# A change to a kernel

A Trainium2 kernel in raw Bass. Each change is traced through the code before it is run; then its result is given, and at the end why.

## The inputs

From the reference program:

~~~python
kernel_name = 'mk_xattn_ffn_d4_seqx_r4_92bfa8'
~~~

The reference program's inputs, by name, type and shape:

~~~text
x: float32 [16, 128, 256]
ctx_1024: float32 [16, 128, 256]
mask_1x1xSxS2_bk0: bool [1, 1, 128, 128]
L0_xattn_Wq: float32 [256, 256]
L0_xattn_bq: float32 [256]
L0_xattn_Wk: float32 [256, 256]
L0_xattn_bk: float32 [256]
L0_xattn_Wv: float32 [256, 256]
L0_xattn_bv: float32 [256]
L0_xattn_Wo: float32 [256, 256]
L0_xattn_bo: float32 [256]
L0_ffn_clip_x: float32 [1]
L0_ffn_clip_down: float32 [1]
L0_ffn_w_gate: float32 [704, 256]
L0_ffn_w_up: float32 [704, 256]
L0_ffn_w_down: float32 [256, 704]
L1_xattn_Wq: float32 [256, 256]
L1_xattn_bq: float32 [256]
L1_xattn_Wk: float32 [256, 256]
L1_xattn_bk: float32 [256]
L1_xattn_Wv: float32 [256, 256]
L1_xattn_bv: float32 [256]
L1_xattn_Wo: float32 [256, 256]
L1_xattn_bo: float32 [256]
L1_ffn_w1: float32 [1024, 256]
L1_ffn_b1: float32 [1024]
L1_ffn_w2: float32 [256, 1024]
L1_ffn_b2: float32 [256]
L2_xattn_Wq: float32 [256, 256]
L2_xattn_bq: float32 [256]
L2_xattn_Wk: float32 [256, 256]
L2_xattn_bk: float32 [256]
L2_xattn_Wv: float32 [256, 256]
L2_xattn_bv: float32 [256]
L2_xattn_Wo: float32 [256, 256]
L2_xattn_bo: float32 [256]
L2_ffn_wi: float32 [1024, 256]
L2_ffn_bi: float32 [1024]
L2_ffn_wo: float32 [256, 1024]
L2_ffn_bo: float32 [256]
L2_ffn_lora_A: float32 [8, 16, 256]
L2_ffn_lora_B: float32 [8, 1024, 16]
L2_ffn_gate_w: float32 [8, 256]
L2_ffn_gate_b: float32 [8]
L3_xattn_q_w: float32 [256, 256]
L3_xattn_k_w: float32 [256, 256]
L3_xattn_norm_w: float32 [256]
L3_xattn_gate_w: float32 [256, 256]
L3_xattn_gate_b: float32 [256]
L3_ffn_Wq: float32 [4, 256, 256]
L3_ffn_bq: float32 [4, 256]
L3_ffn_Wk: float32 [4, 256, 256]
L3_ffn_bk: float32 [4, 256]
L3_ffn_Wv: float32 [4, 256, 256]
L3_ffn_bv: float32 [4, 256]
L3_ffn_Wg1: float32 [256, 128]
L3_ffn_bg1: float32 [128]
L3_ffn_Wg2: float32 [128, 4]
L3_ffn_bg2: float32 [4]
L3_ffn_Wo: float32 [256, 256]
L3_ffn_bo: float32 [256]
~~~

## The kernel

This version passes the check below. Parts that the changes do not touch are left out, as marked.

~~~python
from contextlib import ExitStack
import concourse.bass as bass
from concourse import mybir
F32 = mybir.dt.float32
BF16 = mybir.dt.bfloat16
U8 = mybir.dt.uint8
I32 = mybir.dt.int32
ALU = mybir.AluOpType
ACT = mybir.ActivationFunctionType
AX = mybir.AxisListType
P = 128
NB = 16
D = 256
DC = D // P
NH = 16
DH = D // NH
# ... lines 17 to 19 left out
NS = 2
TURNS = NB // NS
BANK = 512
LN_EPS = 1e-5
# ... lines 24 to 29 left out
class Section:
    def __init__(self, nc, name):
        self.nc, self.name, self.ctx, self.sems = nc, name, ExitStack(), []
    def __enter__(self):
        return self
    def sb(self, name, shape, dt=F32):
        return self.ctx.enter_context(self.nc.sbuf_tensor(f"{self.name}_{name}", shape, dt))
    def ps(self, name, shape, dt=F32):
        return self.ctx.enter_context(self.nc.psum_tensor(f"{self.name}_{name}", shape, dt))
    def sem(self, name):
        s = self.nc.alloc_semaphore(f"{self.name}_{name}")
        self.sems.append(s)
        return s
    def per_stream(self, name):
        return [self.sem(f"{name}{s}") for s in range(NS)]
# ... lines 45 to 52 left out
def arrived(eng, g, *groups):
    for what in groups:
        eng.wait_ge(g.loaded[what], 16 * g.counts[what])
# ... lines 56 to 59 left out
class Turned:
    def __init__(self, sec, banks, lots):
        self.banks, self.lots = banks, lots
        self.ps, self.sb = sec.sem("turned_ps"), sec.sem("turned_sb")
    def tensor(self, pe, ident):
        for n, (sources, _) in enumerate(self.lots):
            if n >= 2:
                pe.wait_ge(self.sb, n - 1)
            for m, src in enumerate(sources):
                rows, cols = src.shape[0], src.shape[1]
                mm = pe.transpose(self.banks[n % 2][0:cols, m * P:m * P + rows], src, ident[0:rows, 0:rows])
            mm.then_inc(self.ps, 1)
    def scalar(self, act):
        for n, (sources, dst) in enumerate(self.lots):
            act.wait_ge(self.ps, n + 1)
            rows = sources[0].shape[0]
            ps = self.banks[n % 2][:, :].rearrange("p (m r) -> p m r", r=P)
            act.copy(dst, ps[:, 0:len(sources), 0:rows]).then_inc(self.sb, 1)
    def wait(self, eng):
        eng.wait_ge(self.sb, len(self.lots))
# ... lines 80 to 114 stand in the diff
class Rsqrt:
    STEPS = 12
    def __init__(self, sec, name, width):
        self.v, self.t, self.y = (sec.sb(f"{name}_{n}", [P, width]) for n in ("v", "t", "y"))
        self.u = sec.sb(f"{name}_u", [P, width])
        self.j = sec.sb(f"{name}_j", [P, width], I32)
        self.s = sec.sem(f"{name}_step")
    def vector(self, dve, src, scale, eps, i):
        n = Rsqrt.STEPS * (i - 1)
        def link(k, ins):
            ins.then_inc(self.s, 1)
            dve.wait_ge(self.s, n + k)
# ... lines 127 to 135 left out
class Pair:
    def __init__(self, first, v):
        self.first, self.v = first, v
        self.pair = bass.ds(first, NS)
# ... lines 140 to 153 left out
def setup(nc, g, a, loads):
    sec = Section(nc, "setup")
    with sec:
        ctx_nat = sec.sb("ctx_nat", [P, NB, D])
        banks = banks_of(sec)
        s_const, s_zero = sec.sem("const"), sec.sem("zero")
        s_ps, s_sb = sec.sem("ctx_ps"), sec.sem("ctx_sb")
        s_ctx, s_two = sec.sem("ctx_in"), sec.sem("two_heads")
        flat = [banks[s][n] for n in range(4) for s in range(NS)]
        with sec.block() as block:
# ... lines 164 to 173 left out
            def _(pool):
# ... lines 175 to 178 left out
                pool.affine_select(out=g.ident[:, :], in_=g.ident[:, :], compare_op=ALU.not_equal, fill=1.0,
                                   base=0, pattern=[[-1, P]], channel_multiplier=1).then_inc(s_const, 1)
# ... lines 181 to 183 left out
                pool.affine_select(out=g.hmask[:, :], in_=g.hmask[:, :], compare_op=ALU.is_ge, fill=0.0,
                                   base=DH - 1, pattern=[[DH, HC]], channel_multiplier=-1).then_inc(s_const, 1)
                pool.affine_select(out=g.causal[:, 0, :], in_=g.causal[:, 0, :], compare_op=ALU.is_ge, fill=-BIG,
                                   base=0, pattern=[[-1, P]], channel_multiplier=1).then_inc(s_const, 1)
            @block.vector
            def _(dve):
                dve.memset(g.eps[:, :], LN_EPS).then_inc(s_const, 1)
                dve.memset(g.onesP[:, :], 1.0).then_inc(s_const, 1)
                dve.memset(g.magic[:, :], MAGIC).then_inc(s_const, 1)
# ... lines 193 to 195 left out
                dve.wait_ge(s_const, 6)
                dve.tensor_copy(g.identb[:, :], g.ident[:, :])
                dve.tensor_reduce(g.minus_quarter[:, :], g.hmask[:, :].rearrange("p (j a) -> p a j", a=2), AX.X,
                                  ALU.add).then_inc(s_two, 1)
                dve.wait_ge(s_two, 1)
                dve.tensor_scalar(g.minus_quarter[:, :], g.minus_quarter[:, :], -(DH ** -0.5), None, ALU.mult)
                for n in range(1, NB, 2):
# ... lines 203 to 207 left out
                    dve.tensor_copy(g.ctxT[:, n, :, :], flat[n % 8][:, 0:D]
# ... lines 209 to 211 left out
            @block.scalar
            def _(act):
                for n in range(0, NB, 2):
# ... lines 215 to 220 stand in the diff
                for n in range(NB):
                    if n % 4 == 0:
                        pe.wait_ge(s_ctx, 16 * NB // 4)
                    if n == 8:
                        pe.wait_ge(s_sb, 8)
                    for c in range(DC):
                        mm = pe.transpose(flat[n % 8][:, c * P:c * P + P], ctx_nat[:, n, c * P:c * P + P],
                                          g.ident[:, :])
                    mm.then_inc(s_ps, 1)
class Seq:
    def __init__(self, b, s, v, nth, earlier):
        self.b, self.s, self.v, self.nth, self.earlier = b, s, v, nth, earlier
class FixedStep:
    def __init__(self, b, count):
        self.b, self.count = b, count
    def at(self, k):
        b = self.b + k
        if not 0 <= b < self.count:
            return None
        return Seq(b, b % 2, b // 2 + 1, lambda t: NQ * (b // 2) + 1 + t, lambda n: self.at(k - n))
class LoopStep:
    def __init__(self, eng, i, odd, known):
        self.eng, self.i, self.odd, self.known = eng, i, odd, known
# ... lines 244 to 249 left out
    def at(self, k):
        n = self.odd + k
        half = n // 2
        return Seq(2 * self.i + n, n % 2, self.snap(1, half + 1), lambda t: self.snap(NQ, NQ * half + 1 + t),
                   lambda m: self.at(k - m))
def sweep(eng, step, ahead=2, behind=2, count=NB):
    first = max(ahead, behind + 1)
    last = count - first
    for b in range(-ahead, first):
        step(FixedStep(b, count))
    with eng.Fori(1, (last - first) // 2 + 1) as i:
        known = {}
        for odd in range(first - 2, first):
            step(LoopStep(eng, i, odd, known))
    for b in range(last, count + behind):
        step(FixedStep(b, count))
PLAIN, PRUNED, MASKED, MIXED = range(4)
NJ = 4
COPIES = {PLAIN: "vvav", PRUNED: "aaaa", MASKED: "vvav", MIXED: "vvav"}
# ... lines 269 to 277 stand in the diff
        two = lambda ap: ap.rearrange("p (c t) -> p c t", c=DC)
        OT, RT, Y = two(G[:, 0:D]), two(G[:, D:2 * D]), G[:, 0:D]
        by_two = lambda ap: ap.rearrange("p (j a e) -> p j a e", a=2, e=DH)
        sbs = lambda nm, shape, dt=F32: [sec.sb(f"{nm}{s}", shape, dt) for s in range(2)]
        xT, ctxT, qT, kT = (sbs(n, [P, DC, P]) for n in ("xT", "ctxT", "qT", "kT"))
# ... lines 283 to 289 left out
        (s_ctx, s_xT_ps, s_xT, s_q_ps, s_k_ps, s_v_ps, s_q, s_k, s_v, s_kbd, s_sc, s_mx, s_ex, s_tp,
         s_or, s_rl, s_rlb, s_rT, s_on, s_y, s_bo, s_x) = (sec.per_stream(n) for n in (
             "ctx_loaded", "xT_ps", "xT", "q_ps", "k_ps", "v_ps", "q", "k", "v", "kbd", "scores", "max",
# ... lines 293 to 299 stand in the diff
            cst, cst2 = sbs("cst", [P, P]), sbs("cst2", [P, P])
            m8 = sbs("m8", [P, 2, 8])
            s_rlz, s_cs, s_ct, s_m1, s_r1, s_m2, s_fill, s_r2, s_keep, s_kT, s_vp = (
                sec.per_stream(n) for n in ("recip_spread", "colsums", "colsums_kept",
                                            "least8", "drop8", "least16", "fill", "drop13", "keep", "keepT_ps",
                                            "v_pruned"))
            CS, KT = F[:, 0:P], G[:, 0:P]
# ... lines 307 to 309 left out
        SETS = 4 if pruned else 2
        if kind == MIXED:
            mix = sbs("mix", [P, g.mixw])
            s_share, s_mixed = ([sec.per_stream(f"{nm}{n}_") for n in range(2)] for nm in ("share", "mixed"))
            lots = (slice(0, g.mixed_at["Wv"]), slice(g.mixed_at["Wv"], g.mixw))
        def weights(s):
            if kind != MIXED:
                return w
            m = mix[s]
            q = {n: m[:, at:at + DC * D].rearrange("p (c n) -> p c n", c=DC) for n, at in g.mixed_at.items()
                 if n[0] == "W"}
            at = g.mixed_at
            q.update(bq=m[:, at["bq"]:at["bq"] + DC], bk=m[:, at["bk"]:at["bk"] + DC], bv=m[:, at["bv"]:at["bv"] + D])
            return q
        kv = xT if kind == MIXED else ctxT
        def copied(eng, q, j):
            eng.wait_ge(s_tp[q.s], q.nth(j))
            out, src = prT[q.s][:, j, :, :], T[j % 2][:, :].rearrange("p (h k) -> p h k", h=2 * DC)
            if COPIES[kind][j] == "a":
                eng.copy(out, src).then_inc(s_pt[j][q.s], 1)
            else:
                eng.tensor_copy(out, src).then_inc(s_pt[j][q.s], 1)
        with sec.block() as block:
            @block.sync
            def _(sp):
                def step(st):
                    new, cur = st.at(2), st.at(0)
                    if new:
                        if cur:
                            sp.wait_ge(s_v_ps[cur.s], cur.v)
                        sp.dma_start(ctxT[new.s][:, :, :], g.ctxT[:, new.b, :, :]).then_inc(s_ctx[new.s], 16)
                if kind != MIXED and not later:
                    sweep(sp, step)
                elif later:
                    share = -(-len(later) // NB)
                    for b in range(-2, NB - 2):
                        step(FixedStep(b, NB))
                        for dst, src, what in later[(b + 2) * share:(b + 3) * share]:
                            sp.dma_start(dst, src, allow_slow_non_contiguous=True).then_inc(g.loaded[what], 16)
            @block.gpsimd
            def _(pool):
                arrived(pool, g, *needs)
                for s in range(2):
                    pool.memset(padded[s][:, :, :, :], 0.0).then_inc(s_set, 1)
                    if pruned:
                        pool.memset(rlz[s][:, :, :], 0.0).then_inc(s_set, 1)
                def step(st):
# ... lines 357 to 364 left out
                    if nxt:
                        s = nxt.s
                        pool.wait_ge(s_k[s], nxt.v)
# ... lines 368 to 372 left out
                    if new:
                        pool.wait_ge(ln.s_xn[new.s], new.v)
                        pool.tensor_tensor(g.x[:, new.b, :], g.x[:, new.b, :], w["bo"], ALU.add
                                           ).then_inc(s_bo[new.s], 1)
                sweep(pool, step)
# ... lines 378 to 387 stand in the diff
                    if before:
# ... lines 389 to 397 stand in the diff
                            mm = pe.matmul(F[:, m * P:m * P + P], W[:, c, m * P:m * P + P], inp[:, c, :],
                                           start=(c == 0), stop=(c == DC - 1))
                    return mm
                def project_k(q, new, prev):
                    if new:
                        pe.wait_ge(s_xT[new.s], new.v)
# ... lines 404 to 407 left out
                    if kind == MIXED:
                        pe.wait_ge(s_mixed[0][q.s], q.v)
                        pe.wait_ge(s_xT[q.s], q.v)
                    else:
                        pe.wait_ge(s_ctx[q.s], 16 * q.v)
                    project(weights(q.s)["Wk"], kv[q.s]).then_inc(s_k_ps[q.s], 1)
                def project_q(q):
                    pe.wait_ge(s_k[q.s], q.v)
                    pe.wait_ge(s_xT[q.s], q.v)
                    project(weights(q.s)["Wq"], xT[q.s]).then_inc(s_q_ps[q.s], 1)
                def project_v(q):
# ... lines 419 to 424 left out
                    mm.then_inc(s_v_ps[q.s], 1)
# ... lines 426 to 484 left out
                def turn_kept(q):
# ... lines 486 to 489 left out
                    pe.transpose(KT, cst2[q.s][:, :], g.ident[:, :]).then_inc(s_kT[q.s], 1)
                def step(st):
# ... lines 492 to 510 left out
                    else:
# ... lines 512 to 517 left out
                        piece(cur, turn_probs, 0)
                        piece(nxt, project_q)
                        piece(cur, turn_probs, 1)
# ... lines 521 to 532 stand in the diff
                    if before:
                        act.wait_ge(s_tp[before.s], before.nth(j))
                    if before and pruned:
                        act.wait_ge(s_cs[before.s], before.v)
                    for h in range(2 * DC):
                        ex = act.activation(pr[q.s][:, j, h, :], S[j][:, h * P:h * P + P], ACT.Exp,
                                            bias=nm[q.s][:, j, h:h + 1], scale=-1.0,
                                            accum_out=ls[q.s][:, j, h // 2, h % 2:h % 2 + 1])
                    ex.then_inc(s_ex[q.s], 1)
# ... lines 542 to 547 stand in the diff
                def share(q, n):
                    if n == 0 and q.earlier(2):
                        act.wait_ge(s_v[q.earlier(2).s], q.earlier(2).v)
                    first = act.value_load(g.chosen[0:1, q.b, 0:1], min_val=0, max_val=3)
                    act.activation(mix[q.s][:, lots[n]], g.experts[:, first, lots[n]], ACT.Copy,
                                   scale=g.gates[:, q.b, 0, :]).then_inc(s_share[n][q.s], 1)
                def step(st):
                    cur, prev, nxt, new, last = st.at(0), st.at(-1), st.at(1), st.at(2), st.at(-LAG)
# ... lines 556 to 572 left out
                    if kind == MIXED:
                        piece(new, share, 1)
                    piece(cur, exp, 2)
# ... lines 576 to 587 stand in the diff
                                      ALU.min).then_inc(s_mx[q.s], 1)
                def row_factors(q):
                    s = q.s
                    dve.wait_ge(s_ex[s], q.nth(NJ - 1))
                    if pruned:
                        dve.reciprocal(rlz[s][:, :, 0:100:33], ls[s][:, :, :, :].rearrange("p j c a -> p j (c a)")
                                       ).then_inc(s_rlz[s], 1)
                    dve.reciprocal(rl[s][:, :, :, :].rearrange("p c j a -> p j c a"), ls[s][:, :, :, :]
                                   ).then_inc(s_rl[s], 1)
                def add_k(q):
                    dve.wait_ge(s_k_ps[q.s], q.v)
                    dve.tensor_tensor(kT[q.s][:, :, :], two(F[:, 0:D]),
                                      weights(q.s)["bk"].unsqueeze(2).to_broadcast([P, DC, P]), ALU.add
                                      ).then_inc(s_k[q.s], 1)
                def add_q(q):
                    dve.wait_ge(s_q_ps[q.s], q.v)
# ... lines 604 to 616 stand in the diff
                    dve.tensor_scalar(cst[q.s][:, ::-1], CS, -1.0, None, ALU.mult).then_inc(s_ct[q.s], 1)
                def drop_eight(q):
                    s = q.s
# ... lines 620 to 628 left out
                def drop_rest(q):
# ... lines 630 to 632 left out
                    dve.tensor_scalar(m8[s][:, 1, NDROP - 8:8], m8[s][:, 1, NDROP - 8:8], 0.0, -BIG,
                                      ALU.mult, ALU.add).then_inc(s_fill[s], 1)
# ... lines 635 to 640 left out
                def keep_values(q):
                    s = q.s
                    dve.wait_ge(s_kT[s], q.v)
                    kept = KT.rearrange("p (j x) -> p j x", x=32)
                    for c in range(DC):
                        ins = dve.tensor_tensor(vp[s][:, c * NJ:c * NJ + NJ, 0:4:3, :],
# ... lines 647 to 649 left out
                    ins.then_inc(s_vp[s], 1)
# ... lines 651 to 667 left out
                def step(st):
# ... lines 669 to 693 left out
                    else:
# ... lines 695 to 701 left out
                        if kind == MIXED:
# ... lines 703 to 705 left out
                        piece(nxt, add_q)
                        mine(cur, 1)
                        if kind == MIXED:
                            piece(new, more, 1)
                        piece(last, add_out)
# ... lines 711 to 717 stand in the diff
TG = 4
NG = NB // TG
def rounded(eng, out, tmp, src, scalar, sem, n, clip=None):
    lo, hi = clip or (-128.0, 127.0)
    eng.tensor_scalar(tmp, src, scalar, MAGIC, ALU.mult, ALU.add).then_inc(sem, 1)
    eng.wait_ge(sem, n + 1)
    eng.tensor_scalar(tmp, tmp, MAGIC + hi, MAGIC + lo, ALU.min, ALU.max).then_inc(sem, 1)
    eng.wait_ge(sem, n + 2)
    eng.tensor_scalar(out, tmp, MAGIC, None, ALU.subtract).then_inc(sem, 1)
    eng.wait_ge(sem, n + 3)
class GlobalMax:
    def __init__(self, sec, name, bank):
        self.ps, self.one = bank, sec.sb(f"{name}_one", [1, 1])
        self.s_row, self.s_one, self.s_all = sec.sem(f"{name}_row"), sec.sem(f"{name}_one"), sec.sem(f"{name}_all")
    def tensor(self, pe, g, col, s_col, n):
        pe.wait_ge(s_col, n)
        pe.transpose(self.ps[0:1, 0:P], col, g.ident[:, :]).then_inc(self.s_row, 1)
        pe.wait_ge(self.s_one, 1)
        pe.matmul(self.ps[:, P:P + 1], g.onesP[0:1, :], self.one[:, :], start=True, stop=True
                  ).then_inc(self.s_all, 1)
# ... lines 738 to 742 left out
def fake_quant_ffn(nc, g, w):
    sec = Section(nc, "L0f")
    with sec:
        ln = LayerNorm(sec, g)
# ... lines 747 to 756 left out
        s_sc, s_w, s_iw, s_w2, s_amax, s_col, s_xq = (sec.sem(n) for n in (
# ... lines 758 to 760 left out
        with ExitStack() as early:
            xn_all = early.enter_context(nc.sbuf_tensor("L0f_xn_all", [P, NB, D], F32))
            lots = [([w[n][:, f + m, c * P:c * P + P] for m in range(3)], wT[n][:, c, f * P:(f + 3) * P])
# ... lines 764 to 767 left out
            with sec.block() as block:
# ... lines 769 to 793 left out
                def _(act):
# ... lines 795 to 801 left out
                    for n, name in enumerate(("gate", "up", "down")):
                        act.wait_ge(s_iw, n + 1)
                        for f in range(w[name].shape[1]):
                            row = w[name][:, f, :]
                            ins = act.activation(row, row, ACT.Identity, bias=g.magic[:, 0:1],
# ... lines 807 to 816 left out
                def _(dve):
# ... lines 818 to 830 left out
                    with dve.Fori(1, NG + 1) as i:
                        for m in range(TG):
                            b = TG * i - TG + m
                            xn = dve.tensor_scalar(xn_all[:, b, :], g.x[:, b, :], ln.mv[:, b, 0:1],
# ... lines 835 to 910 left out
        with sec.block() as block:
            @block.scalar
            def _(act):
                def step(old, cur, nxt):
                    for s in range(NS):
                        if nxt:
                            hb = h[:, :, bass.ts(nxt.b(s), P)]
                            act.activation(hb, hb, ACT.Identity, bias=g.magic[:, 0:1], scale=act_scale[:, 7:8]
                                           ).then_inc(s_hr[s], 1)
                    for s in range(NS):
                        if cur:
                            act.wait_ge(s_hc[s], cur.v)
                            if old:
                                act.wait_ge(s_y[s], old.v)
# ... lines 925 to 930 stand in the diff
                    if nxt:
                        for s in range(NS):
# ... lines 933 to 936 left out
                    if old:
# ... lines 938 to 941 left out
                        for s in range(NS):
                            b = old.b(s)
                            dve.wait_ge(s_yt[s], old.v)
                            dve.tensor_tensor(g.x[:, b, :], yt[:, s, :], g.x[:, b, :], ALU.add).then_inc(s_x[s], 1)
# ... lines 946 to 963 left out
def bitlinear_ffn(nc, g, w):
    sec = Section(nc, "L1f")
    F = 1024
    FC = F // P
    with sec:
        ln = LayerNorm(sec, g)
# ... lines 970 to 991 left out
        with ExitStack() as early:
            wq = [early.enter_context(nc.sbuf_tensor(f"L1f_w{n}q", [P, 8, D] if n == 0 else [P, DC, F], BF16))
                  for n in range(2)]
            flat = T2[0] + T2[1] + H[0]
            lots = [([wq[0][:, f + m, c * P:c * P + P] for m in range(4)],
# ... lines 997 to 1000 left out
            s_t_ps, s_t_sb = sec.sem("turned_ps"), sec.sem("turned_sb")
            with sec.block() as block:
# ... lines 1003 to 1021 left out
                def _(dve):
# ... lines 1023 to 1032 left out
                    for n in range(2):
                        src = w[f"w{n + 1}"]
                        rounded(dve, wq[n][:, :, :], src, src, winv[:, n:n + 1], s_wst, 2 + 3 * n, (-1.0, 1.0))
                        dve.memset(g.pad[0:1, n:n + 1], 0.0).then_inc(s_wq, 1)
        with sec.block() as block:
# ... lines 1038 to 1048 left out
            def _(act):
                ln.scalar_start(act)
                act.activation(warm[:, :], g.eps[:, :], ACT.Gelu)
                def step(old, cur, nxt):
# ... lines 1053 to 1068 left out
                    if nxt:
                        for s in range(NS):
                            act.wait_ge(s_qT_ps[0][s], nxt.v)
                            act.activation(xqT[s][:, :, :], XT[s].rearrange("p (c t) -> p c t", c=DC),
                                           ACT.Identity, bias=g.nmagic[:, 0:1]).then_inc(s_qT[0][s], 1)
# ... lines 1074 to 1078 left out
                    if old:
                        for s in range(NS):
                            act.wait_ge(s_qT_ps[1][s], old.v)
                            for m in range(2):
                                cp = act.activation(hqT[s][:, 4 * m:4 * m + 4, :],
                                                    T2[s][m][:, :].rearrange("p (c t) -> p c t", c=4),
# ... lines 1085 to 1090 stand in the diff
                ln.vector_start(dve)
                dve.tensor_tensor(ms[:, :], ln.mv[:, :, 1], ln.rstd[:, :, 0], ALU.mult).then_inc(s_ms, 1)
                dve.wait_ge(s_ms, 1)
                dve.tensor_tensor(ms[:, :], ms[:, :], ln.rstd[:, :, 0], ALU.mult).then_inc(s_ms, 1)
                dve.wait_ge(s_ms, 2)
                r0 = rs0.vector(dve, ms[:, :], 1.0, 1e-5, 1)
                def factors(k, r, v):
# ... lines 1098 to 1103 left out
                    dve.reciprocal(fac[:, k, :], t).then_inc(s_f3[k], 1)
# ... lines 1105 to 1107 left out
                def take_h(q, s):
                    for m in range(2):
                        dve.wait_ge(s_h_ps[s][m], q.v)
                        dve.scalar_tensor_tensor(out=hp[s][:, m * BANK:(m + 1) * BANK], in0=H[s][m][:, :],
                                                 scalar=deq[:, 0, s:s + 1], in1=w["b1"][:, m * BANK:(m + 1) * BANK],
                                                 op0=ALU.mult, op1=ALU.add).then_inc(s_h[s][m], 1)
                def step(old, cur, nxt):
                    if nxt:
                        for s in range(NS):
                            ln.vector_norm(dve, s, nxt.b(s))
                        for s in range(NS):
                            dve.wait_ge(ln.s_xn[s], nxt.v)
# ... lines 1120 to 1193 left out
class TopTwo:
    STEPS = 11
    def __init__(self, sec, name, rows, groups, n):
        self.shape = [rows, groups, n]
        self.m, self.f = (sec.sb(f"{name}_{k}", [rows, 2, groups]) for k in ("m", "f"))
        self.c, self.d, self.one = (sec.sb(f"{name}_{k}", [rows, 2, groups, n]) for k in ("c", "d", "one"))
        self.rest = sec.sb(f"{name}_rest", self.shape)
        self.s = sec.sem(f"{name}_step")
    def vector(self, dve, g, lg, v):
        n, shape = TopTwo.STEPS * (v - 1), self.shape
        def link(k, ins):
            ins.then_inc(self.s, 1)
            dve.wait_ge(self.s, n + k)
        order = g.order[0:shape[0], 0:shape[2]].unsqueeze(1).to_broadcast(shape)
        src = lg
        for k in range(2):
# ... lines 1210 to 1215 left out
            if k == 0:
                link(6, dve.scalar_tensor_tensor(out=self.rest[:, :, :], in0=one, scalar=-BIG, in1=lg, op0=ALU.mult,
                                                 op1=ALU.add))
                src = self.rest[:, :, :]
def lora_ffn(nc, g, w):
    sec = Section(nc, "L2f")
    E, R, F = 8, 16, 1024
    FC = F // P
    with sec:
        ln = LayerNorm(sec, g)
        U = [[sec.ps(f"inner{s}_{t}", [P, BANK]) for t in range(2)] for s in range(NS)]
        X, Y = ([sec.ps(f"{n}{s}", [P, BANK]) for s in range(NS)] for n in ("x_turned", "y_ps"))
# ... lines 1228 to 1231 left out
        xT, xTb, y = sbs("xT", [P, DC, P]), sbs("xTb", [P, DC, P]), sbs("y", [P, D])
# ... lines 1233 to 1238 left out
        lots = [([w["wi"][:, f + m, c * P:c * P + P] for m in range(4)],
# ... lines 1240 to 1246 left out
        turn_w = Turned(sec, [U[0][0], U[1][0]], lots)
        (s_xT_ps, s_xT, s_xTb, s_t_ps, s_lg, s_ta, s_taT_ps, s_taT, s_first, s_y_ps, s_y, s_x) = (
            sec.per_stream(n) for n in ("xT_ps", "xT", "xTb", "lora_ps", "logits", "masked", "maskedT_ps",
                                        "maskedT", "first_made", "y_ps", "y", "x_done"))
# ... lines 1251 to 1256 left out
        with sec.block() as block:
# ... lines 1258 to 1323 left out
            def _(act):
# ... lines 1325 to 1327 left out
                def step(old, cur, nxt):
                    if cur:
                        for s in range(NS):
                            act.wait_ge(s_xT[s], cur.v)
                            if old:
                                act.wait_ge(s_first[s], old.v)
                            act.copy(xTb[s][:, :, :], xT[s][:, :, :]).then_inc(s_xTb[s], 1)
                        act.wait_ge(s_dl, cur.v)
                        act.activation(dl[:, :, :], dl[:, :, :], ACT.Exp).then_inc(s_e, 1)
# ... lines 1337 to 1342 left out
                    if cur:
                        for s in range(NS):
# ... lines 1345 to 1347 left out
                            act.copy(tb[s][:, :, :], Y[s][:, 0:2 * P].rearrange("p (k t) -> p k t", k=2)
                                     ).then_inc(s_taT[s], 1)
                    if nxt:
                        for s in range(NS):
                            act.wait_ge(s_xT_ps[s], nxt.v)
                            if cur:
                                act.wait_ge(s_xTb[s], cur.v)
# ... lines 1355 to 1360 stand in the diff
                pool.tensor_tensor(bo2[:, :], w["bo"], w["bo"], ALU.add).then_inc(s_bo2, 1)
            @block.vector
            def _(dve):
                arrived(dve, g, "L2_ffn")
                dve.wait_ge(s_bo2, 1)
                ln.vector_start(dve)
# ... lines 1367 to 1434 left out
def gated_attention(nc, g, w, ctx_dram):
    sec = Section(nc, "L3a")
    SCALE = D ** -0.5
    with sec:
        ln = LayerNorm(sec, g)
        X, Z, L, H = ([sec.ps(f"{n}{s}", [P, BANK]) for s in range(NS)] for n in (
# ... lines 1441 to 1445 left out
        xn, nm, xnT, qT, z, mem = (sided(n, shape) for n, shape in (
# ... lines 1447 to 1449 left out
        turn_w = Turned(sec, [X[0], X[1]], [square_lot(w["gate_w"], gwT)])
# ... lines 1451 to 1459 left out
        with sec.block() as block:
# ... lines 1461 to 1530 left out
            def _(act):
# ... lines 1532 to 1534 left out
                act.copy(qk[:, :, :], Z[0][:, :].rearrange("p (c n) -> p c n", c=DC)).then_inc(s_qk, 1)
                two = lambda ap: ap.rearrange("p (c t) -> p c t", c=DC)
                def step(cur, nxt):
# ... lines 1538 to 1543 left out
                    if cur:
                        k = cur.s
                        for s in range(NS):
                            act.wait_ge(s_nb[k][s], cur.v)
                            act.activation(lgt[s][:, :, :], lgt[s][:, :, :], ACT.Exp, bias=mx[s][:, 1:2], scale=SCALE,
                                           accum_out=den[s][:, 0:1]).then_inc(s_p[k][s], 1)
                    for s in range(NS):
                        if nxt:
                            act.wait_ge(s_q_ps[j][s], nxt.v)
                            act.copy(qT[j][s][:, :, :], two(Z[s][:, D:2 * D])).then_inc(s_q[j][s], 1)
                        if cur:
                            act.wait_ge(s_pT_ps[k][s], cur.v)
                            act.copy(pT[s][:, :, :], two(L[s][:, D:2 * D])).then_inc(s_pT[k][s], 1)
                    if nxt:
                        for s in range(NS):
# ... lines 1559 to 1564 stand in the diff
                    if nxt:
                        j = nxt.s
                        for s in range(NS):
                            b = NS * nxt.b + s
                            pool.wait_ge(s_xn[j][s], nxt.v)
                            pool.tensor_tensor(g.x[:, b, :], g.x[:, b, :], xn[j][s][:, :], ALU.add
                                               ).then_inc(s_base[j][s], 1)
                        for s in range(NS):
                            pool.wait_ge(s_ez[j][s], nxt.v)
                            pool.tensor_tensor(z[j][s][:, :], z[j][s][:, :], g.onesP[:, 0:1].to_broadcast([P, D]),
                                               ALU.add).then_inc(s_ap1[j][s], 1)
                run(pool, step)
            @block.vector
            def _(dve):
                arrived(dve, g, "L3_xattn")
                ln.vector_start(dve)
                dve.tensor_tensor(ms[:, :], ln.mv[:, :, 1], ln.rstd[:, :, 0], ALU.mult).then_inc(s_ms, 1)
                dve.wait_ge(s_ms, 1)
                dve.tensor_tensor(ms[:, :], ms[:, :], ln.rstd[:, :, 0], ALU.mult).then_inc(s_ms, 1)
                dve.wait_ge(s_ms, 2)
                r = rs.vector(dve, ms[:, :], 1.0, 1e-6, 1)
                def step(cur, nxt):
                    if nxt:
                        j = nxt.s
                        for s in range(NS):
                            b = NS * nxt.b + s
                            dve.tensor_scalar(xn[j][s][:, :], g.x[:, b, :], ln.mv[:, b, 0:1], ln.rstd[:, b, :],
                                              ALU.subtract, ALU.mult).then_inc(s_xn[j][s], 1)
                        for s in range(NS):
                            b = NS * nxt.b + s
                            dve.wait_ge(s_xn[j][s], nxt.v)
# ... lines 1596 to 1598 left out
                    if cur:
                        k = cur.s
                        for s in range(NS):
                            dve.wait_ge(s_l_ps[k][s], cur.v)
                            dve.tensor_tensor(lgt[s][:, :, :], L[s][:, 0:D].rearrange("p (k t) -> p k t", k=2),
                                              g.causal[:, :, :], ALU.add).then_inc(s_lg[k][s], 1)
# ... lines 1605 to 1609 left out
                        for s in range(NS):
                            dve.wait_ge(s_ap1[k][s], cur.v)
                            dve.reciprocal(z[k][s][:, :], z[k][s][:, :]).then_inc(s_al[k][s], 1)
                    if nxt:
                        for s in range(NS):
                            dve.wait_ge(s_q[j][s], nxt.v)
                            dve.tensor_tensor(z[j][s][:, :], Z[s][:, 0:D], w["gate_b"], ALU.add).then_inc(s_z[j][s], 1)
                    if cur:
                        for s in range(NS):
                            dve.wait_ge(s_p[k][s], cur.v)
                            dve.reciprocal(den[s][:, 1:2], den[s][:, 0:1]).then_inc(s_rd[k][s], 1)
                        for s in range(NS):
# ... lines 1622 to 1632 left out
                            dve.tensor_tensor(g.x[:, b, :], d[s][:, :], g.x[:, b, :], ALU.add).then_inc(s_x[k][s], 1)
# ... lines 1634 to 1636 left out
                            dve.bn_stats(g.stats[:, NS * cur.b + s, :], g.x[:, NS * cur.b + s, :])
                run(dve, step)
def expert_gates(nc, g, w):
# ... lines 1640 to 1646 stand in the diff
        lg, dg = sec.sb("logits", [NB, E]), sec.sb("spread", [NB, NB, E])
        sw = sec.sb("shares", [NB, 4])
        wt = sec.sb("shares_and_places", [NB, E])
        tk = TopTwo(sec, "top", NB, 1, E)
        s_mr, s_ps, s_pool, s_hid_ps, s_hid, s_lg_ps, s_lg, s_e, s_st, s_g_ps = (sec.sem(n) for n in (
# ... lines 1652 to 1654 left out
        s_corr = sec.sem("correction")
        with sec.block() as block:
            @block.tensor
            def _(pe):
# ... lines 1659 to 1673 left out
                pe.matmul(bank[0][2][0:NB, 0:E], hid[:, :], w["Wg2"][:, 0, :], start=True, stop=True).then_inc(s_lg_ps, 1)
                pe.wait_ge(s_st, 5)
                pe.matmul(bank[0][3][:, 0:NB * E], g.onesP[0:NB, :], dg[:, :, :], start=True, stop=True).then_inc(s_g_ps, 1)
            @block.scalar
            def _(act):
# ... lines 1679 to 1681 left out
                act.activation(hid[:, :], bank[0][1][0:HID, 0:NB], ACT.Relu, bias=w["bg1"][:, 0:1]).then_inc(s_hid, 1)
                act.wait_ge(s_st, 1)
                act.activation(sw[:, 1:2], sw[:, 0:1], ACT.Exp).then_inc(s_e, 1)
# ... lines 1685 to 1717 left out
def finish(nc, g, out):
    sec = Section(nc, "finish")
    with sec:
        s_out = sec.sem("out")
        with sec.block() as block:
            @block.sync
            def _(sp):
                sp.dma_start(out.rearrange("b p d -> p b d"), g.x[:, :, :]).then_inc(s_out, 16)
                sp.wait_ge(s_out, 16)
def program(nc, a, out):
    g = Globals()
    with ExitStack() as whole:
        scope = [whole]
        def sb(name, shape, dt=F32):
            return scope[-1].enter_context(nc.sbuf_tensor(name, shape, dt))
# ... lines 1733 to 1740 left out
        def load(what, name, shape, src, dt=F32):
            t = sb(name, shape, dt)
            t = t[tuple(slice(None) for _ in shape)]
            loading(what, t, src)
# ... lines 1745 to 1751 left out
            return load(what, name, [P, a[name].shape[0]], a[name].partition_broadcast(P))
        g.x = sb("x_all", [P, NB, D])
# ... lines 1754 to 1759 stand in the diff
        g.gates, g.chosen = sb("gates", [P, NB, 2, 1]), sb("chosen", [1, NB, 2], I32)
        g.mask = load("mask", "mask", [P, P], a["mask_1x1xSxS2_bk0"].rearrange("a b q k -> (a b q) k"), U8)
        g.eps, g.magic, g.nmagic, g.onesP = (sb(n, [P, k]) for n, k in (
            ("eps", 1), ("magic", 1), ("minus_magic", 1), ("onesP", P)))
        def xattn(n):
            what = f"L{n}_xattn"
            w = {k: matrix(what, f"{what}_{k}") for k in ("Wq", "Wk", "Wv", "Wo")}
            w.update({k: column(what, f"{what}_{k}") for k in ("bq", "bk")})
            w.update({k: row(what, f"{what}_{k}") for k in ("bv", "bo")})
# ... lines 1769 to 1772 left out
        for k in ("gate", "up"):
            f0[k] = sb(f"L0_ffn_{k}", [P, FC0, D])[:, :, :]
            src, full = a[f"L0_ffn_w_{k}"], F0 // P * P
# ... lines 1776 to 1811 left out
        for e in range(E3):
            for k, at in g.mixed_at.items():
                src = a[f"L3_ffn_{k}"][e]
# ... lines 1815 to 1819 left out
                else:
                    loading("L3_ffn", g.experts[:, e, at:at + DC], src.rearrange("(c p) -> p c", p=P))
        f3 = {k: matrix("L3_ffn", f"L3_ffn_{k}") for k in ("Wo", "Wg1", "Wg2")}
# ... lines 1823 to 1827 left out
        expert_gates(nc, g, f3)
        attention(nc, g, "L3f", MIXED, f3, None, ["L3_ffn"])
# ... lines 1830 to 1839 stand in the diff
        'clip_x', 'clip_down', 'w_gate', 'w_up', 'w_down')] + [f'L1_ffn_{k}' for k in ('w1', 'b1', 'w2', 'b2')] + [
    f'L2_ffn_{k}' for k in ('wi', 'bi', 'wo', 'bo', 'lora_A', 'lora_B', 'gate_w', 'gate_b')] + [
    f'L3_xattn_{k}' for k in ('q_w', 'k_w', 'norm_w', 'gate_w', 'gate_b')] + [f'L3_ffn_{k}' for k in (
        'Wq', 'bq', 'Wk', 'bk', 'Wv', 'bv', 'Wg1', 'bg1', 'Wg2', 'bg2', 'Wo', 'bo')]
# ... lines 1844 to 1857 left out
~~~

## The check

Each version is built for the chip and then run in the instruction-level simulator with its race detector on. The run must end, and the outputs must be finite and agree with the reference within bounds. A version can fail by a data race, a semaphore race, a deadlock, NaN or inf, wrong values, a read of memory that it has not written, or a refusal by the build. The simulator fills memory that was never written with NaN and refuses most reads of bytes that still belong to an earlier tile.

## Change 1, to the kernel above

~~~diff
--- before.py
+++ after.py
@@ -80,35 +80,41 @@
 def square_lot(src, dst):
     return ([src[:, m, c * P:c * P + P] for c in range(DC) for m in range(DC)],
             dst[:, :, :].rearrange("p c (m n) -> p (c m) n", n=P))
+def load_table(act, g, function):
+    act.activation(g.early[:, :], g.eps[:, :], function)
 class LayerNorm:
-    def __init__(self, sec, g):
+    def __init__(self, sec, g, kept=None):
         self.g = g
         self.std, self.t1, self.t2 = sec.sb("ln_std", [P, NB]), sec.sb("ln_t1", [P, NB]), sec.sb("ln_t2", [P, NB])
         self.r0, self.rstd = sec.sb("ln_r0", [P, NB]), sec.sb("ln_rstd", [P, NB, 1])
         self.mv = sec.sb("ln_mv", [P, NB, 2])
+        if kept:
+            self.mv, self.rstd = kept
         self.xn = [sec.sb(f"xn{s}", [P, D]) for s in range(NS)]
         self.s_aggr, self.s_std, self.s_step = sec.sem("ln_aggr"), sec.sem("ln_std"), sec.sem("ln_step")
         self.s_xn = sec.per_stream("xn")
-    def vector_start(self, dve):
-        for b in range(NB):
+    def vector_part(self, dve, n, lo, hi):
+        def link(k, ins):
+            ins.then_inc(self.s_step, 1)
+            dve.wait_ge(self.s_step, 4 * n + k)
+        var, r0, t1, t2 = self.mv[:, lo:hi, 1], self.r0[:, lo:hi], self.t1[:, lo:hi], self.t2[:, lo:hi]
+        for b in range(lo, hi):
             ins = dve.bn_aggr(self.mv[:, b, :], self.g.stats[:, b, :])
         ins.then_inc(self.s_aggr, 1)
-        var = self.mv[:, :, 1]
-        dve.wait_ge(self.s_std, 1)
-        dve.reciprocal(self.r0[:, :], self.std[:, :]).then_inc(self.s_step, 1)
-        dve.wait_ge(self.s_step, 1)
-        dve.scalar_tensor_tensor(out=self.t1[:, :], in0=var, scalar=LN_EPS, in1=self.r0[:, :], op0=ALU.add,
-                                 op1=ALU.mult).then_inc(self.s_step, 1)
-        dve.wait_ge(self.s_step, 2)
-        dve.scalar_tensor_tensor(out=self.t2[:, :], in0=self.t1[:, :], scalar=-0.5, in1=self.r0[:, :],
-                                 op0=ALU.mult, op1=ALU.mult).then_inc(self.s_step, 1)
-        dve.wait_ge(self.s_step, 3)
-        dve.scalar_tensor_tensor(out=self.rstd[:, :, 0], in0=self.t2[:, :], scalar=1.5, in1=self.r0[:, :],
-                                 op0=ALU.add, op1=ALU.mult).then_inc(self.s_step, 1)
-        dve.wait_ge(self.s_step, 4)
+        dve.wait_ge(self.s_std, n + 1)
+        link(1, dve.reciprocal(r0, self.std[:, lo:hi]))
+        link(2, dve.scalar_tensor_tensor(out=t1, in0=var, scalar=LN_EPS, in1=r0, op0=ALU.add, op1=ALU.mult))
+        link(3, dve.scalar_tensor_tensor(out=t2, in0=t1, scalar=-0.5, in1=r0, op0=ALU.mult, op1=ALU.mult))
+        link(4, dve.scalar_tensor_tensor(out=self.rstd[:, lo:hi, 0], in0=t2, scalar=1.5, in1=r0,
+                                         op0=ALU.add, op1=ALU.mult))
+    def scalar_part(self, act, n, lo, hi):
+        act.wait_ge(self.s_aggr, n + 1)
+        act.activation(self.std[:, lo:hi], self.mv[:, lo:hi, 1], ACT.Sqrt, bias=self.g.eps[:, 0:1]
+                       ).then_inc(self.s_std, 1)
+    def vector_start(self, dve):
+        self.vector_part(dve, 0, 0, NB)
     def scalar_start(self, act):
-        act.wait_ge(self.s_aggr, 1)
-        act.activation(self.std[:, :], self.mv[:, :, 1], ACT.Sqrt, bias=self.g.eps[:, 0:1]).then_inc(self.s_std, 1)
+        self.scalar_part(act, 0, 0, NB)
     def vector_norm(self, dve, s, b):
         dve.tensor_scalar(self.xn[s][:, :], self.g.x[:, b, :], self.mv[:, b, 0:1], self.rstd[:, b, :],
                           ALU.subtract, ALU.mult).then_inc(self.s_xn[s], 1)
@@ -215,6 +221,8 @@
                     act.wait_ge(s_ps, n + 1)
                     act.copy(g.ctxT[:, n, :, :], flat[n % 8][:, 0:D]
                              .rearrange("p (c t) -> p c t", c=DC)).then_inc(s_sb, 1)
+                act.wait_ge(s_const, 6)
+                load_table(act, g, ACT.Sqrt)
             @block.tensor
             def _(pe):
                 pe.wait_ge(s_const, 6)
@@ -269,9 +277,10 @@
 def attention(nc, g, name, kind, w, turned, needs, later=()):
     sec = Section(nc, name)
     pruned = kind == PRUNED
+    first_step = 2 if kind == MIXED else 0
     LAG = 2 if pruned else 1
     with sec:
-        ln = LayerNorm(sec, g)
+        ln = LayerNorm(sec, g, (g.kept_mv, g.kept_rstd) if kind == MIXED else None)
         S = [sec.ps(f"scores{j}", [P, BANK]) for j in range(NJ)]
         T = [sec.ps(f"probsT{n}", [P, BANK]) for n in range(2)]
         F, G = sec.ps("projected", [P, BANK]), sec.ps("values", [P, BANK])
@@ -293,7 +302,15 @@
              "exp", "probsT_ps", "values_and_recips", "recip", "recip_wide", "recipT", "out", "y", "bo_added", "x_done"))
         s_pt = [sec.per_stream(f"probsT{j}_") for j in range(NJ)]
         s_set = sec.sem("padding_set")
-        turn_w = Turned(sec, S, turned) if turned else None
+        if turned:
+            s_w_ps, s_w = ({k: sec.sem(f"{n}_{k}") for k in turned} for n in ("turned_ps", "turned"))
+            turned_in = dict(zip(("Wk", "Wv", "Wq", "Wo"), S))
+        def w_turned(eng, k):
+            if turned:
+                eng.wait_ge(s_w[k], 1)
+        def take_turned(copy, eng, k):
+            eng.wait_ge(s_w_ps[k], 1)
+            copy(w[k][:, :, :], turned_in[k][:, :].rearrange("p (c n) -> p c n", c=DC)).then_inc(s_w[k], 1)
         if pruned:
             vp = sbs("vp", [P, NH // 2, 4, DH])
             rlz = sbs("rlz", [P, NJ, P])
@@ -378,10 +395,6 @@
             @block.tensor
             def _(pe):
                 arrived(pe, g, *needs)
-                if turn_w:
-                    turn_w.tensor(pe, g.ident)
-                    turn_w.wait(pe)
-                pe.wait_ge(s_set, SETS)
                 def turn_x(q):
                     pe.wait_ge(ln.s_xn[q.s], q.v)
                     before, nearer = q.earlier(2), q.earlier(1)
@@ -389,9 +402,11 @@
                         pe.wait_ge(s_v[before.s], before.v)
                     elif nearer:
                         pe.wait_ge(s_xT[nearer.s], nearer.v)
+                    turn_x_into(F, q.s)
+                def turn_x_into(bank, s):
                     for c in range(DC):
-                        mm = pe.transpose(F[:, c * P:c * P + P], ln.xn[q.s][:, c * P:c * P + P], g.ident[:, :])
-                    mm.then_inc(s_xT_ps[q.s], 1)
+                        mm = pe.transpose(bank[:, c * P:c * P + P], ln.xn[s][:, c * P:c * P + P], g.ident[:, :])
+                    mm.then_inc(s_xT_ps[s], 1)
                 def project(W, inp):
                     for m in range(DC):
                         for c in range(DC):
@@ -521,12 +536,40 @@
                         piece(last, project_out)
                         piece(cur, turn_probs, 2)
                         piece(nxt, project_v)
-                sweep(pe, step)
+                def turn_weight(k):
+                    for m, src in enumerate(turned[k]):
+                        mm = pe.transpose(turned_in[k][:, m * P:m * P + P], src, g.ident[:, :])
+                    mm.then_inc(s_w_ps[k], 1)
+                def fill():
+                    if turned:
+                        turn_weight("Wk")
+                        turn_weight("Wv")
+                    w_turned(pe, "Wk")
+                    project(w["Wk"], g.ctxT[:, 0]).then_inc(s_k_ps[0], 1)
+                    for s, bank in ((0, T[1]), (1, G)):
+                        pe.wait_ge(ln.s_xn[s], 1)
+                        turn_x_into(bank, s)
+                    if turned:
+                        turn_weight("Wq")
+                    w_turned(pe, "Wv")
+                    for c in range(DC):
+                        mm = pe.matmul(T[0][:, 0:D], g.ctxT[:, 0, c, :], w["Wv"][:, c, :],
+                                       start=(c == 0), stop=(c == DC - 1))
+                    mm.then_inc(s_v_ps[0], 1)
+                    w_turned(pe, "Wq")
+                    pe.wait_ge(s_k[0], 1)
+                    pe.wait_ge(s_xT[0], 1)
+                    project(w["Wq"], xT[0]).then_inc(s_q_ps[0], 1)
+                    if turned:
+                        turn_weight("Wo")
+                        for k in ("Wq", "Wo"):
+                            w_turned(pe, k)
+                if kind != MIXED:
+                    fill()
+                pe.wait_ge(s_set, SETS)
+                sweep(pe, step, ahead=first_step)
             @block.scalar
             def _(act):
-                ln.scalar_start(act)
-                if turn_w:
-                    turn_w.scalar(act)
                 def exp(q, j):
                     act.wait_ge(s_mx[q.s], q.nth(j))
                     before = q.earlier(2 if pruned else 1)
@@ -542,6 +585,19 @@
                 def copy_x(q):
                     act.wait_ge(s_xT_ps[q.s], q.v)
                     act.copy(xT[q.s][:, :, :], two(F[:, 0:D])).then_inc(s_xT[q.s], 1)
+                def fill():
+                    ln.scalar_part(act, 0, 0, NS)
+                    if turned:
+                        take_turned(act.copy, act, "Wk")
+                    for s, bank in ((0, T[1]), (1, G)):
+                        act.wait_ge(s_xT_ps[s], 1)
+                        act.copy(xT[s][:, :, :], two(bank[:, 0:D])).then_inc(s_xT[s], 1)
+                    ln.scalar_part(act, 1, NS, NB)
+                    load_table(act, g, ACT.Exp)
+                    if turned:
+                        take_turned(act.copy, act, "Wo")
+                if kind != MIXED:
+                    fill()
                 def copy_recips(q):
                     act.wait_ge(s_or[q.s], q.v)
                     act.copy(rT[:, :, :], RT).then_inc(s_rT[q.s], 1)
@@ -576,12 +632,12 @@
                     mine(cur, 0)
                     piece(cur, exp, 3)
                     mine(cur, 1)
-                sweep(act, step)
+                sweep(act, step, ahead=first_step)
+                load_table(act, g, ACT.Sqrt)
             @block.vector
             def _(dve):
                 arrived(dve, g, *needs)
                 dve.wait_ge(s_set, SETS)
-                ln.vector_start(dve)
                 def least(q, j):
                     dve.wait_ge(s_sc[q.s], q.nth(j))
                     dve.tensor_reduce(nm[q.s][:, j, :], S[j][:, :].rearrange("p (h k) -> p h k", h=2 * DC), AX.X,
@@ -604,13 +660,13 @@
                     dve.tensor_tensor(qT[q.s][:, :, :], two(F[:, 0:D]),
                                       weights(q.s)["bq"].unsqueeze(2).to_broadcast([P, DC, P]), ALU.add
                                       ).then_inc(s_q[q.s], 1)
-                def add_v(q):
+                def add_v(q, bank=F):
                     before = q.earlier(2)
                     if pruned and before:
                         dve.wait_ge(s_vp[before.s], before.v)
                     dve.wait_ge(s_v_ps[q.s], q.v)
                     out = v[q.s][:, :, :, :] if pruned else v[q.s][:, :, 0:4:3, :]
-                    dve.tensor_tensor(out, by_two(F[:, 0:D]), by_two(weights(q.s)["bv"]), ALU.add
+                    dve.tensor_tensor(out, by_two(bank[:, 0:D]), by_two(weights(q.s)["bv"]), ALU.add
                                       ).then_inc(s_v[q.s], 1)
                 def take_sums(q):
                     dve.wait_ge(s_cs[q.s], q.v)
@@ -711,7 +767,26 @@
                         piece(far, norm_x)
                         mine(cur, 2)
                     piece(nxt, add_v)
-                sweep(dve, step, ahead=3)
+                def fill():
+                    q = FixedStep(0, NB).at(0)
+                    ln.vector_part(dve, 0, 0, NS)
+                    for s in range(NS):
+                        ln.vector_norm(dve, s, s)
+                    if turned:
+                        take_turned(dve.tensor_copy, dve, "Wv")
+                    add_k(q)
+                    if turned:
+                        take_turned(dve.tensor_copy, dve, "Wq")
+                    add_v(q, T[0])
+                    ln.vector_part(dve, 1, NS, NB)
+                    add_q(q)
+                    dve.wait_ge(s_xT_ps[0], 1)
+                    ln.vector_norm(dve, 0, NS)
+                if kind == MIXED:
+                    sweep(dve, step, ahead=3)
+                else:
+                    fill()
+                    sweep(dve, step, ahead=0, behind=2)
 QMAX = 127.0
 F0 = 704
 FC0 = -(-F0 // P)
@@ -925,6 +1000,7 @@
                             act.activation(hq[:, s, :, :], h[:, :, bass.ts(cur.b(s), P)], ACT.Identity,
                                            bias=g.nmagic[:, 0:1]).then_inc(s_hq[s], 1)
                 sweep_pairs(act, step)
+                load_table(act, g, ACT.Sqrt)
             @block.vector
             def _(dve):
                 def step(old, cur, nxt):
@@ -1085,6 +1161,7 @@
                                                     ACT.Identity, bias=g.nmagic[:, 0:1])
                             cp.then_inc(s_qT[1][s], 1)
                 sweep_pairs(act, step)
+                load_table(act, g, ACT.Sqrt)
             @block.vector
             def _(dve):
                 arrived(dve, g, "L1_ffn")
@@ -1355,6 +1432,7 @@
                             act.copy(xT[s][:, :, :], X[s][:, 0:D].rearrange("p (c t) -> p c t", c=DC)
                                      ).then_inc(s_xT[s], 1)
                 sweep_pairs(act, step)
+                load_table(act, g, ACT.Sqrt)
             @block.gpsimd
             def _(pool):
                 arrived(pool, g, "L2_ffn")
@@ -1559,6 +1637,7 @@
                             act.wait_ge(s_z[j][s], nxt.v)
                             act.activation(z[j][s][:, :], z[j][s][:, :], ACT.Exp, scale=-1.0).then_inc(s_ez[j][s], 1)
                 run(act, step)
+                load_table(act, g, ACT.Sqrt)
             @block.gpsimd
             def _(pool):
                 def step(cur, nxt):
@@ -1640,7 +1719,7 @@
     sec = Section(nc, "L3g")
     E, HID = 4, 128
     with sec:
-        ln = LayerNorm(sec, g)
+        ln = LayerNorm(sec, g, (g.kept_mv, g.kept_rstd))
         bank = banks_of(sec)
         r, mr = sec.sb("r", [P, NB, 1]), sec.sb("mr", [P, NB])
         pooled, hid = sec.sb("pooled", [P, DC, NB]), sec.sb("hid", [HID, NB])
@@ -1754,6 +1833,7 @@
         g.stats = sb("stats", [P, NB, 6])
         g.ctxT = sb("ctxT_all", [P, NB, DC, P])
         g.ident, g.hmask, g.causal = sb("ident", [P, P]), sb("hmask", [P, HC]), sb("causal", [P, 2, P])
+        g.early, g.kept_mv, g.kept_rstd = sb("early", [P, 1]), sb("kept_mv", [P, NB, 2]), sb("kept_rstd", [P, NB, 1])
         g.minus_quarter = sb("minus_quarter", [P, 2])
         g.pad, g.pads = sb("pad", [1, PADS]), 0
         g.order, g.hidden, g.identb = sb("order", [P, 8]), sb("hidden", [P, P], BF16), sb("identb", [P, P], BF16)
@@ -1830,10 +1910,10 @@
         finish(nc, g, out)
 def turned_attention(nc, g, name, kind, w, needs, later=()):
     with ExitStack() as ctx:
-        t, lots = dict(w), []
+        t, lots = dict(w), {}
         for k in ("Wq", "Wk", "Wv", "Wo"):
             t[k] = ctx.enter_context(nc.sbuf_tensor(f"{name}_{k}T", [P, DC, D], F32))[:, :, :]
-            lots.append(square_lot(w[k], t[k]))
+            lots[k] = square_lot(w[k], t[k])[0]
         attention(nc, g, name, kind, t, lots, needs, later)
 _INS = ['x', 'ctx_1024', 'mask_1x1xSxS2_bk0'] + [f'L{n}_xattn_{k}' for n in range(3) for k in (
     'Wq', 'bq', 'Wk', 'bk', 'Wv', 'bv', 'Wo', 'bo')] + [f'L0_ffn_{k}' for k in (
~~~

### Trace

1. Hunks in order.
- LayerNorm: optional `kept` mv/rstd; `vector_part`/`scalar_part` over `lo:hi`, with `s_aggr`, `s_std`, `s_step`. `load_table` writes `g.early`.
- setup: ACT waits `s_const` 6, then a Sqrt load.
- attention setup: `kept` for MIXED; `Turned` becomes `s_w_ps[k]`, `s_w[k]` over `S[0..3]`.
- tensor: the early turn and the `s_set` wait move; `turn_x_into`; `fill` uses S, T[0], T[1], F, G; the sweep starts at 0 unless MIXED.
- scalar: `fill`, then the sweep from 0.
- vector: `add_v` takes a bank; `fill`, then the sweep from 0.
- Sqrt loads at four section ends; expert_gates uses `kept`; `g.early`, `kept_mv`, `kept_rstd` are new; `lots` becomes a dict.

2. Split norm. For n=0, blocks 0..1: the last `bn_aggr` raises `s_aggr` to 1, ACT waits 1 and raises `s_std` to 1, and DVE waits 1. The links wait `s_step` 1..4. For n=1, blocks 2..15: `s_aggr` 2, `s_std` 2, `s_step` 5..8. The slices are disjoint. Sections that call the old names get n=0 over 0..16. The counts agree.

3. Kept statistics. MIXED drops `scalar_start` and `vector_start`. Who writes `g.kept_mv`? expert_gates builds its LayerNorm with the same pair and runs before `attention(... MIXED ...)`. Its own start calls stand in left-out lines. The two sections run in that order and no printed line between them changes `g.x`.

4. Table loads. `g.eps` is read in setup after `s_const` reaches 6: three Pool increments and three DVE ones are printed, eps among them. `g.early` is written only by ACT, and nobody reads it.

5. Weight turns. PE fills S[0] (Wk), S[1] (Wv), S[2] (Wq) and S[3] (Wo), each 4*128 columns, one bank. ACT takes Wk and Wo; DVE takes Wv and Wq. Could scores of block 0 overwrite one? PE waits `s_w` for Wk and Wv before their projections and for Wq and Wo at the end of `fill`. All four banks are drained by the time the sweep starts.

6. Can `fill` deadlock? DVE norms xn[0] and xn[1] after ACT's first Sqrt, then takes Wv, whose turn PE issued first. `add_k` needs PE's k projection, which needs `s_w["Wk"]` from ACT. PE then waits `s_xn` 1 on both streams and turns x into T[1] and G. ACT copies both and does the second Sqrt once DVE reaches `bn_aggr` for n=1. DVE gets there after `add_k`, Wq and `add_v`; PE's Wq turn follows the x turns, and its v matmul needs only Wv. PE's q projection needs `s_k[0]` and `s_xT[0]`, both earlier on their queues. No cycle.

7. F in `fill`. k goes to F, `s_k[0]`=1 says DVE has drained it, and q goes to F afterwards. v goes to T[0]. At step 0 `turn_x(2)` waits `s_v[0]` >= 1. Does that still cover q's read of F? `add_v` now precedes `add_q` on DVE, so `s_v[0]` no longer implies it. The score matmuls of block 0 need qT and thus `s_q[0]`, but their place against `turn_x` is in left-out lines 492 to 517. This remains an unproved suspicion and carries no verdict.

8. T and G after `fill`. Probabilities of block 0 enter T only after `s_ex`. Exp follows ACT's T[1] and G copies on its queue, and needs `s_mx` from DVE work queued after `add_v` has read T[0]. Those banks are covered.

9. xn and sweep indices. DVE formerly normed 0, 1, 2 at b=-3, -2, -1; `fill` does 0, 1 and then, after `s_xT_ps[0]` >= 1, block 2 into xn[0]. The sweep from b=0 norms 3. `first = max(0, 3)` = 3, `last` = 13, and the loop makes (13-3)//2 = 5 trips of two blocks, 3..12, then 13 onward. PE at b=0 turns 2 and projects 1. A middle trip still finds its counters equal to `v`, since `fill` gave one increment to each of `s_k_ps[0]`, `s_q_ps[0]`, `s_v_ps[0]`, `s_k[0]`, `s_q[0]`, `s_v[0]` and to both `s_xT`.

10. v padding. DVE's `add_v` writes v[0] after `dve.wait_ge(s_set, SETS)`. PE reads no padded tile in `fill` and waits `s_set` before the sweep. This closes.

11. Context loads on SP, unchanged. `sweep(sp, step)` starts at -2: b=-2 sends block 0 to ctxT[0] with `s_ctx[0]` += 16; b=-1 sends block 1 to ctxT[1]; b=0 does `sp.wait_ge(s_v_ps[0], 1)` and sends block 2 to ctxT[0]. Formerly PE's `pe.wait_ge(s_ctx[q.s], 16 * q.v)` for block 0 came before `s_v_ps[0]`, so that wait also proved the first DMA had landed.

12. Is it still proved? Block 0's k now reads `g.ctxT[:, 0]` and v reads `g.ctxT[:, 0, c, :]`. Neither waits for `s_ctx[0]`. The PE sweep starts at 0, so its `project_k` calls start with block 1, on `s_ctx[1]`. The first `s_ctx[0]` wait is for block 2, at 32. `s_v_ps[0]` reaches 1 with no edge from the block 0 DMA.

13. Two DMAs therefore write all of ctxT[0] with only issue order between them. Does the SP queue order them? The Trainium skill's "DMA: Bandwidth & Descriptors" says two DMAs through the same engine or queue are not ordered in their writes, and that only the completion semaphore gives an order. PE's wait for 32 proves both landed, not which landed last. The pattern stands in both SP branches, so every non-MIXED attention has it, the first included. ctxT[1] is sound: block 1 waits 16 before `s_v_ps[1]`.

14. Semaphore view. 32 on `s_ctx[0]` needs both full increments, and block 4's DMA waits `s_v_ps[0]` 2, after PE has seen 32. No premature pass arises, so the fault is in the memory writes.

15. Weighing. The unordered double write of ctxT[0] is present on every schedule in the first attention. The F question is only possible. The remaining doubt is whether the detector credits same-queue DMAs with order, or sees the first long finished. The forecast is a data race on ctxT[0] between the loads of block 0 and block 2.

Verdict before the run: it fails with a data race (chance of passing: 17 in 100).

### Result

The version failed with a data race.

~~~text
RaceCondition: Single-core race (core 0)
WRITE(L0a_ctxT0) without proper synchronization with prior op WRITE(L0a_ctxT0) that updates L0a_ctx_loaded0 to 16, but this WRITE only waited on L0a_ctx_loaded0 >= 0 since its last clear or decrement (1 increments before that are not counted). Both are SDMA packets (numbered per (queue, engine) ring, over the whole run, in the order their producers registered them): prior is packets on HWDGE queue of SP (qSPDynamicHW) engines 0,1,2,3,4,5,6,7,8,9,10,11,12,13,14,15 (#14 on engine 0); current is packets on HWDGE queue of SP (qSPDynamicHW) engines 0,1,2,3,4,5,6,7,8,9,10,11,12,13,14,15 (#20 on engi [cut]
Prior Instruction I-228 :  SP DMACopy out=[dt.float32@L0a_ctxT0_set:[[256, 128], [1, 256]]] in=[dt.float32@ctxT_all_set:[[4096, 128], [1, 256]]] queue=qSPDynamicHW mode=Copy oob_is_err=True cce_op=AluOpType.bypass single_packet=False ant_dge_precooked=False  update:S[L0a_ctx_loaded0]+=16
Current Instruction I-235 :  SP DMACopy wait:S[L0a_v_ps0]>=1 out=[dt.float32@L0a_ctxT0_set:[[256, 128], [1, 256]]] in=[dt.float32@ctxT_all_set+512:[[4096, 128], [1, 256]]] queue=qSPDynamicHW mode=Copy oob_is_err=True cce_op=AluOpType.bypass single_packet=False ant_dge_precooked=False  update:S[L0a_ctx_loaded0]+=16
Prior Instruction Traceback:
  File 
~~~

## Trying a fix

Steps 11 to 13 found this: I-228 and I-235 are block 0 and block 2 into `L0a_ctxT0`; I-235 waits only `L0a_v_ps0` >= 1. PE must again wait for 16 before that increment. Step 7's `F` order, likely another lost edge, gets a wait on `s_q[0]`.

~~~diff
--- before.py
+++ after.py
@@ -553,4 +553,5 @@
                         turn_weight("Wq")
                     w_turned(pe, "Wv")
+                    pe.wait_ge(s_ctx[0], 16)
                     for c in range(DC):
                         mm = pe.matmul(T[0][:, 0:D], g.ctxT[:, 0, c, :], w["Wv"][:, c, :],
@@ -565,4 +566,5 @@
                         for k in ("Wq", "Wo"):
                             w_turned(pe, k)
+                    pe.wait_ge(s_q[0], 1)
                 if kind != MIXED:
                     fill()
~~~

PE sees 16 on `s_ctx[0]` before it raises `s_v_ps[0]`, so the block 2 load follows the landed block 0 load in both SP branches. Neither counter rises again before its wait, and `add_q` needs nothing that PE issues after `fill`, so no cycle forms. The wait on `s_q[0]` keeps block 2's turned x out of `F` until q is read. A second fault in left-out step lines is the remaining risk. Chance of passing: 77 in 100.

The patched version passed the check.

The pass confirms that the wait for 16 on `s_ctx[0]` cures the race; the patched version was not run on a chip. "PE must again wait" is too strong: a wait on SP before block 2's load would do. The wait on `s_q[0]` guesses at left-out lines, and no run tested it alone. It may be more order than needed, and holds PE's sweep until `add_q` is done. `fill` keeps its form.

## Why change 1 failed

The rule comes from the Trainium skill's "DMA: Bandwidth & Descriptors": writes of DMAs on one queue are not ordered, and the full completion count is what orders them. Before the change, `pe.wait_ge(s_ctx[q.s], 16 * q.v)` for block 0 protected the tile, because it came before the rise of `s_v_ps[0]`. By that page a chip could be harmed: block 0's bytes could land last, and block 2's projections would read them. No run on a chip shows a wrong result.

The trace in hindsight. The forecast was right. Steps 11 to 13 decided it, and they hold. Step 1 counts Sqrt loads at four section ends, but the diff adds five besides the one in setup, since attention also ends with one; the verdict does not rest on that count. Step 3 rests on expert_gates' left-out start calls. Step 7 left F's reuse before `add_q` open because of left-out lines. The patched version waits for `s_q[0]` at the end of `fill`, which orders that reuse whatever those lines hold, so its pass does not show whether the order was missing. The failing run reported one race, and it lies in `ctxT[0]`. Step 15's doubt, whether the detector credits same-queue DMAs with order, is settled by the message: it does not for these two writes.

To carry over. When a prologue reads its data from another buffer and drops a wait on a DMA's semaphore, check whether a later DMA into the tile that the first one filled relied on that wait through another engine's semaphore. Issue on the same queue does not replace it.
